# A change to a kernel

A Trainium2 kernel in raw Bass. Each change is traced through the code before it is run; then its result is given, and at the end why.

## The inputs

From the reference program:

~~~python
kernel_name = 'mk_conv_preact_d1_conv_nchw256_54c41c'
_drawn_inputs = setup_inputs
def setup_inputs(seed: int = 0):
    np.random.seed(seed)
    _w = jnp.asarray
    def _rec_inputs():
        import jax
        import jax.numpy as jnp
        _gk = jax.random.key(seed)
        x = -0.0003957 + 1 * jax.random.normal(jax.random.fold_in(_gk, 1), (64, 256, 28, 28), jnp.float32)
        return x
    x = _rec_inputs()
    def _L0_conv_setup():
        import jax, jax.numpy as jnp
        import numpy as np
        from jax import lax
        K = 8
        SCALE = 100.0
        @jax.custom_vjp
        def bin_w(x):
            return jnp.sign(x)
        def _bin_w_fwd(x):
            return (jnp.sign(x), None)
        def _bin_w_bwd(_, g):
            return (g,)
        bin_w.defvjp(_bin_w_fwd, _bin_w_bwd)
        @jax.custom_vjp
        def bin_a(x):
            return jnp.sign(x)
        def _bin_a_fwd(x):
            return (jnp.sign(x), x)
        def _bin_a_bwd(x, g):
            return (g * jnp.clip(2.0 - jnp.abs(2.0 * x), 0.0, None),)
        bin_a.defvjp(_bin_a_fwd, _bin_a_bwd)
        @jax.custom_vjp
        def sdp(m, z, rv):
            return (rv @ z)[0] + m
        def _sdp_fwd(m, z, rv):
            return ((rv @ z)[0] + m, rv)
        def _sdp_bwd(rv, g):
            grad_m = g
            grad_z = rv.T @ g[None, :] * np.sqrt(SCALE)
            return (grad_m, grad_z, jnp.zeros_like(rv))
        sdp.defvjp(_sdp_fwd, _sdp_bwd)
        def _forward(x, M, Z, alpha, rv):
            N = M.size
            m = M.reshape(N)
            z = Z.reshape(K, N)
            A = m * m + jnp.sum(z * z, axis=0) / SCALE
            inv = lax.rsqrt(A)
            m_used = m + lax.stop_gradient(m * inv - m)
            z_used = z + lax.stop_gradient(z * inv - z)
            w = sdp(m_used, z_used, rv)
            bw = bin_w(w).reshape(M.shape)
            ba = bin_a(x)
            out = lax.conv_general_dilated(ba, bw, window_strides=(1, 1), padding=((1, 1), (1, 1)), dimension_numbers=('NCHW', 'OIHW', 'NCHW'))
            return out * alpha
        key = jax.random.key(seed)
        k1, k2, k3, k4, k5 = jax.random.split(key, 5)
        x = jax.random.normal(k1, (64, 256, 28, 28), dtype=jnp.float32)
        M = jax.random.normal(k2, (256, 256, 3, 3), dtype=jnp.float32)
        Z = jax.random.normal(k3, (8, 256, 256, 3, 3), dtype=jnp.float32)
        alpha = jax.random.uniform(k4, (256, 1, 1), dtype=jnp.float32)
        rv = jax.random.normal(k5, (1, 8), dtype=jnp.float32) * np.float32(1.0 / np.sqrt(SCALE))
        return {'x': x, 'M': M, 'Z': Z, 'alpha': alpha, 'rv': rv}
    _L0_conv_all = _L0_conv_setup()
    _L0_conv_in = {k: v for k, v in _L0_conv_all.items() if k in ('M', 'Z', 'alpha', 'rv', )}
    del _L0_conv_all
    return {
        "x": x,
        "L0_conv_M": _L0_conv_in["M"],
        "L0_conv_Z": _L0_conv_in["Z"],
        "L0_conv_alpha": _L0_conv_in["alpha"],
        "L0_conv_rv": _L0_conv_in["rv"],
    }
def setup_inputs(seed=0):
    import zlib
    import numpy as np
    out = dict(_drawn_inputs(seed))
    spreads = {}
    factors = {}
    for name, (base, spread) in spreads.items():
        noise = np.random.default_rng([zlib.crc32(name.encode()), seed]).standard_normal(out[name].shape)
        drawn = base * np.exp(spread * noise) if base else spread * noise
        out[name] = jnp.asarray(drawn.astype(out[name].dtype))
    for name, factor in factors.items():
        out[name] = (out[name] * factor).astype(out[name].dtype)
    return out
~~~

## The kernel

This version passes the check below. Lines that stand in the diff are not repeated here, as marked.

~~~python
from contextlib import ExitStack
import concourse.bass as bass
from concourse import mybir
P = 128
ALU = mybir.AluOpType
ACT = mybir.ActivationFunctionType
BF16 = mybir.dt.bfloat16
F32 = mybir.dt.float32
GROUPS = 32
GN_EPS = 1e-5
Z_SCALE = 100.0
BODY = 8
LOAD_LEAD = 6
STAT_LEAD = 4
# ... lines 15 to 20 stand in the diff
    K, CO, CI, KH, KW = Z.shape
    HALVES = C // P
    assert HALVES == 2 and CO == C and CI == C and N % BODY == 0 and KH == 3 and KW == 3
    PIX = H * W
    TR = H // 2
# ... lines 26 to 37 stand in the diff
    out_v = out.rearrange("n (h p) a b -> n p h (a b)", p=P)
    z_v = Z.rearrange("k o i a b -> o k (i a b)")
    m_v = M.rearrange("o i a b -> o (i a b)")
    alpha_v = alpha.rearrange("(h p) a b -> h p (a b)", p=P)
    with ExitStack() as ctx:
        def sb(name, shape, dt):
            return ctx.enter_context(nc.sbuf_tensor(name, shape, dt))
        def psum(name, shape, dt):
            return ctx.enter_context(nc.psum_tensor(name, shape, dt))
        def sem(name):
            return ctx.enter_context(nc.semaphore(name))
        x_sb = sb("x_sb", [P, BODY, HALVES, PIX], F32)
# ... lines 50 to 64 stand in the diff
        alpha_sb = sb("alpha_sb", [P, HALVES], F32)
# ... lines 66 to 71 stand in the diff
        bn = sb("bn", [P, 2, 2, 6], F32)
        chan = sb("chan", [P, SMALL, 4], F32)
        grp = sb("grp", [P, SMALL, 4], F32)
# ... lines 75 to 81 stand in the diff
        odd_part = sb("odd_part", [P, 2, HALF_PIX], F32)
        even_ps = [psum(f"even_ps{i}", [P, 512], F32) for i in range(4)]
        odd_ps = [psum(f"odd_ps{i}", [P, 512], F32) for i in range(2)]
# ... lines 85 to 91 stand in the diff
        borders_zero = sem("borders_zero")
# ... lines 93 to 116 stand in the diff
        m2_done = sem("m2_done")
        m3_done = sem("m3_done")
        m0_done = sem("m0_done")
        m1_copied = sem("m1_copied")
        diff_done = sem("diff_done")
        odd_part_done = sem("odd_part_done")
        odd_out = sem("odd_out")
        even_out = sem("even_out")
        def need(eng, s, value):
            if not (isinstance(value, int) and value <= 0):
                eng.wait_ge(s, value)
        def rows_of(slot, h, parity):
            return x_sb[:, slot, h, :].rearrange("p (t r w) -> p t r w", r=2, w=W)[:, :, parity, :]
        block = ctx.enter_context(nc.Block())
        @block.sync
        def _(sp):
            sp.dma_start(rv_sb[:], rv.to_broadcast([P, K])).then_inc(consts_loaded, 16)
            for h in range(HALVES):
# ... lines 135 to 144 stand in the diff
                sp.dma_start(x_sb[:, s], x_v[i0 + s]).then_inc(x_loaded[s], 16)
            def store(i0, s):
                sp.wait_ge(odd_out, (i0 + s + 1) * HALVES)
                sp.wait_ge(even_out, (i0 + s + 1) * HALVES)
# ... lines 149 to 157 stand in the diff
                    store(i0, s)
                    t = s + LOAD_LEAD
                    if t < BODY:
                        load(i0, t, first)
                    elif not last:
                        load(i0 + BODY, t - BODY, False)
            body(0, True, False)
            with sp.Fori(BODY, N - 2 * BODY + 1, BODY) as i0:
                body(i0, False, False)
            body(N - BODY, False, True)
            for s in range(BODY):
# ... lines 169 to 185 stand in the diff
                need(pe, grp_copied, i)
                pe.matmul(grp_ps[:, 0:2], avg_sums[:], chan[:, k % SMALL, 0:2], start=True, stop=True)
                pe.matmul(grp_ps[:, 2:4], avg_means[:], chan[:, k % SMALL, 2:4], start=True, stop=True).then_inc(grp_done, 1)
            def product(bank, point, row0, step, s, h, start, stop):
                for ch in range(HALVES):
                    for kw in range(KW):
                        e = points[:, s % SMALL, ch, row0:row0 + step * (TR - 1) + 1:step, kw:kw + W]
                        mm = pe.matmul(bank[:, 0:HALF_PIX], u[:, ch, point, kw, h * P:(h + 1) * P], e,
                                       start=start and ch == 0 and kw == 0,
                                       stop=stop and ch == HALVES - 1 and kw == KW - 1, skip_group_check=True)
                return mm
            def finish(t, k):
                s, h = divmod(k, HALVES)
                need(pe, odd_out, t - 1)
# ... lines 200 to 210 stand in the diff
                    i, t = i0 + s, i0 * HALVES + k
                    if h == 0:
                        pe.wait_ge(points_done, (i + 1) * 3)
                    need(pe, even_out, t - 3)
                    product(even_ps[k % 4], 1, E12, 1, s, h, True, False).then_inc(m1_done, 1)
                    if not (first and k == 0):
                        finish(t - 1, (k - 1) % (BODY * HALVES))
                    pe.wait_ge(m1_copied, t + 1)
                    product(even_ps[k % 4], 2, E12 + TR, 1, s, h, False, False).then_inc(m2_done, 1)
                    if h == 0 and not (last and s + GROUP_LEAD >= BODY):
                        group(i + GROUP_LEAD, s + GROUP_LEAD)
            body(0, True, False)
            with pe.Fori(BODY, N - 2 * BODY + 1, BODY) as i0:
                body(i0, False, False)
            body(N - BODY, False, True)
            finish(TILES - 1, BODY * HALVES - 1)
# ... lines 227 to 253 stand in the diff
            def sums(i0, s):
                act.wait_ge(x_loaded[s], (i0 + BODY) * 2)
                need(act, act_sums_done, (i0 + s) * 2)
                nc.scalar.activation(unread[:, 0], x_sb[:, s, 0], ACT.Copy,
                                     accum_out=chan[:, s % SMALL, 0:1]).then_inc(act_sums_done, 1)
                nc.scalar.activation(unread[:, 1], x_sb[:, s, 0], ACT.Square,
                                     accum_out=chan[:, s % SMALL, 1:2]).then_inc(act_sums_done, 1)
            def copy_group(i, s):
                act.wait_ge(grp_done, i + 1)
# ... lines 263 to 296 stand in the diff
                    if s + ahead < BODY or not last:
                        f(i0 + s + ahead, (s + ahead) % BODY)
                for k in range(BODY * HALVES):
                    s, h = divmod(k, HALVES)
                    t = i0 * HALVES + k
                    act.wait_ge(m1_done, t + 1)
                    need(act, diff_done, t - 1)
                    nc.scalar.activation(m1_two[:, k % 2], even_ps[k % 4][:, 0:HALF_PIX], ACT.Copy,
                                         scale=alpha_two[:, h:h + 1]).then_inc(m1_copied, 1)
                    if h == 0:
                        lead(deviation, s, SIGN_LEAD)
                        if s + STAT_LEAD < BODY:
                            sums(i0, s + STAT_LEAD)
                        elif not last:
                            sums(i0 + BODY, s + STAT_LEAD - BODY)
                    else:
                        lead(copy_group, s, GROUP_LEAD)
                        lead(image_signs, s, SIGN_LEAD)
            body(0, True, False)
            with act.Fori(BODY, N - 2 * BODY + 1, BODY) as i0:
                body(i0, False, False)
            body(N - BODY, False, True)
        @block.gpsimd
        def _(pool):
            made = [0]
            def after(ins):
                made[0] += 1
                ins.then_inc(const_step, 1)
                pool.wait_ge(const_step, made[0])
# ... lines 326 to 331 stand in the diff
                after(nc.gpsimd.affine_select(out=v, in_=v, compare_op=ALU.is_ge, fill=0.0, base=0,
                                              pattern=[[-CPG, P // CPG], [0, CPG]], channel_multiplier=1))
                after(nc.gpsimd.affine_select(out=v, in_=v, compare_op=ALU.is_ge, fill=0.0, base=CPG - 1,
                                              pattern=[[CPG, P // CPG], [0, CPG]], channel_multiplier=-1))
            nc.gpsimd.memset(signs[:], 0.0).then_inc(borders_zero, 1)
            steps = [0]
            def then(ins):
# ... lines 339 to 365 stand in the diff
                n = i * 2 + steps[0]
                mean = grp[:, k, 0:4:2]
                nc.gpsimd.tensor_tensor(mean_sq[:, k], mean, mean, ALU.mult).then_inc(pool_step, 1)
                pool.wait_ge(pool_step, n + 1)
                nc.gpsimd.tensor_tensor(var[:, k], grp[:, k, 1:4:2], mean_sq[:, k], ALU.subtract).then_inc(pool_step, 1)
                pool.wait_ge(pool_step, n + 2)
                if between:
                    between()
                nc.gpsimd.tensor_scalar(var_eps[:, k], var[:, k], 0.0, GN_EPS, ALU.max, ALU.add).then_inc(var_done, 1)
            def odd(t, k):
                s, h = divmod(k, HALVES)
                v = odd_part[:, k % 2].rearrange("p (a b) -> p a b", b=W)
                pool.wait_ge(diff_done, t + 1)
                nc.gpsimd.tensor_tensor(v, v, rows_of(s, h, 1), ALU.add).then_inc(odd_part_done, 1)
            for s in range(GROUP_LEAD):
                variance(s, s)
            def body(i0, first, last):
                for k in range(BODY * HALVES):
                    s, h = divmod(k, HALVES)
                    def odd_before():
                        if not (first and k == 0):
                            odd(i0 * HALVES + k - 1, (k - 1) % (BODY * HALVES))
                    if h == 1 and (s + GROUP_LEAD < BODY or not last):
                        variance(i0 + s + GROUP_LEAD, (s + GROUP_LEAD) % BODY, odd_before)
                    else:
                        odd_before()
            body(0, True, False)
            with pool.Fori(BODY, N - 2 * BODY + 1, BODY) as i0:
                body(i0, False, False)
            body(N - BODY, False, True)
            odd(TILES - 1, BODY * HALVES - 1)
        @block.vector
        def _(dve):
            steps = [0]
            def then(ins):
                steps[0] += 1
                ins.then_inc(dve_step, 1)
                dve.wait_ge(dve_step, steps[0])
            dve.wait_ge(consts_loaded, 16 * (1 + HALVES))
# ... lines 405 to 440 stand in the diff
                if first_output:
                    first_output()
                nc.vector.bn_aggr(chan[:, k, 2:4], bn[:, b].rearrange("p c k -> p (c k)")).then_inc(dve_step, 1)
                dve.wait_ge(dve_step, n + 3)
                if second_output:
                    second_output()
# ... lines 447 to 460 stand in the diff
                sg = signs[:, s % 2]
                pt = points[:, s % SMALL]
                nc.vector.tensor_tensor(pt[:, :, 0:H].rearrange("p h a b -> p h (a b)"), sg[:, :, 0:H * PW],
                                        sg[:, :, 2 * PW:(H + 2) * PW], ALU.subtract).then_inc(points_done, 1)
                pairs = sg[:, :, PW:(H + 1) * PW].rearrange("p h (t r b) -> p h t r b", r=2, b=PW)
                r1, r2 = pairs[:, :, :, 0], pairs[:, :, :, 1]
                nc.vector.tensor_tensor(pt[:, :, E12:E12 + TR], r1, r2, ALU.add).then_inc(points_done, 1)
                nc.vector.tensor_tensor(pt[:, :, E12 + TR:PROWS], r2, r1, ALU.subtract).then_inc(points_done, 1)
            def diff(t, k):
                h = k % HALVES
                dve.wait_ge(m2_done, t + 1)
                dve.wait_ge(m1_copied, t + 1)
                nc.vector.scalar_tensor_tensor(out=odd_part[:, k % 2], in0=even_ps[k % 4][:, 0:HALF_PIX],
                                               scalar=alpha_neg[:, h:h + 1], in1=m1_two[:, k % 2],
                                               op0=ALU.mult, op1=ALU.add).then_inc(diff_done, 1)
            def odd_output(t, k):
                s, h = divmod(k, HALVES)
                dve.wait_ge(m3_done, t + 1)
                dve.wait_ge(odd_part_done, t + 1)
                nc.vector.scalar_tensor_tensor(
                    out=rows_of(s, h, 1), in0=odd_ps[k % 2][:, 0:HALF_PIX].rearrange("p (a b) -> p a b", b=W),
                    scalar=alpha_sb[:, h:h + 1], in1=odd_part[:, k % 2].rearrange("p (a b) -> p a b", b=W),
                    op0=ALU.mult, op1=ALU.add).then_inc(odd_out, 1)
            def even_output(t, k):
                s, h = divmod(k, HALVES)
                dve.wait_ge(m0_done, t + 1)
                nc.vector.scalar_tensor_tensor(
# ... lines 488 to 498 stand in the diff
                    s, h = divmod(k, HALVES)
                    t = i0 * HALVES + k
                    if not (first and k == 0):
                        diff(t - 1, (k - 1) % (BODY * HALVES))
                    if h == 0:
# ... lines 504 to 510 stand in the diff
                        sums(i, (s + STAT_LEAD) % BODY, lambda: odd_output(*before), lambda: even_output(*before))
                    elif not (first and k == 0):
                        odd_output(*before)
                        even_output(*before)
            body(0, True, False)
            with dve.Fori(BODY, N - 2 * BODY + 1, BODY) as i0:
                body(i0, False, False)
            body(N - BODY, False, True)
            diff(TILES - 1, BODY * HALVES - 1)
            odd_output(TILES - 1, BODY * HALVES - 1)
            even_output(TILES - 1, BODY * HALVES - 1)
_INS = ['x', 'L0_conv_M', 'L0_conv_Z', 'L0_conv_alpha', 'L0_conv_rv']
def kernel(**inputs):
    import numpy as _np
    import concourse.bacc as _bacc
    from concourse import mybir as _mybir
    from concourse.bass_utils import run_bass_kernel_spmd as _run
    nc = _bacc.Bacc("TRN2", target_bir_lowering=False, num_devices=1)
    arrays, args = {}, []
    for name in _INS:
        a = _np.ascontiguousarray(inputs[name])
        arrays[f"in_{name}_dram"] = a
        args.append(nc.dram_tensor(f"in_{name}_dram", a.shape, _mybir.dt.from_np(a.dtype), kind="ExternalInput").ap())
    args.append(nc.dram_tensor("out_0_dram", inputs["x"].shape, _mybir.dt.float32, kind="ExternalOutput").ap())
    conv_preact(nc, *args)
    r = _run(nc, [arrays], core_ids=[0])
    return r.results[0]["out_0_dram"]
~~~

## The check

Each version is built for the chip and then run in the instruction-level simulator with its race detector on. The run must end, and the outputs must be finite and agree with the reference within bounds. A version can fail by a data race, a semaphore race, a deadlock, NaN or inf, wrong values, a read of memory that it has not written, or a refusal by the build. The simulator fills memory that was never written with NaN and refuses most reads of bytes that still belong to an earlier tile.

## Change 1, to the kernel above

~~~diff
--- before.py
+++ after.py
@@ -15,6 +15,9 @@
 GROUP_LEAD = 3
 SIGN_LEAD = 2
 POINT_LEAD = 1
+ZR = 4
+SQ = 2
+QR = 4
 SMALL = 4
 def conv_preact(nc, x, M, Z, alpha, rv, out):
     N, C, H, W = x.shape
@@ -26,12 +29,16 @@
     HALF_PIX = TR * W
     PH, PW = H + 2, W + 2
     TAPS = KH * KW
-    CB = 64
+    CB = 32
     CHUNKS_PER_HALF = CI // CB
     CHUNKS = HALVES * CHUNKS_PER_HALF
     CW = CB * TAPS
     CPG = C // GROUPS
     TILES = N * HALVES
+    PARTS = CHUNKS_PER_HALF // HALVES
+    INV_LAG = 1
+    SIGN_LAG = 3
+    CONST_STEPS = 3 * 2 + 2 * 3
     E12 = H
     PROWS = H + 2 * TR
     x_v = x.rearrange("n (h p) a b -> n p h (a b)", p=P)
@@ -50,15 +57,13 @@
         signs = sb("signs", [P, 2, HALVES, PH * PW], BF16)
         points = sb("points", [P, SMALL, HALVES, PROWS, PW], BF16)
         u = sb("u", [P, HALVES, 4, KW, CO], BF16)
-        z_sb = sb("z_sb", [P, 2, K, CW], F32)
-        m_sb = sb("m_sb", [P, 2, CW], F32)
-        z_sq = sb("z_sq", [P, K, CW], F32)
-        m_sq = sb("m_sq", [P, 2, CW], F32)
-        a_sum = sb("a_sum", [P, 2, CW], F32)
-        root = sb("root", [P, 2, CW], F32)
-        inv = sb("inv", [P, CW], F32)
-        q = sb("q", [P, 2, CW], F32)
-        w_sign = sb("w_sign", [P, 2, 2 * CW], BF16)
+        z_sb = sb("z_sb", [P, ZR, K, CW], F32)
+        m_sb = sb("m_sb", [P, ZR, CW], F32)
+        z_sq = sb("z_sq", [P, SQ, K, CW], F32)
+        m_sq = sb("m_sq", [P, SQ, CW], F32)
+        inv = sb("inv", [P, QR, CW], F32)
+        q = sb("q", [P, QR, CW], F32)
+        w_sign = sb("w_sign", [P, 2, PARTS * CW], BF16)
         g_half = sb("g_half", [P, 2, KH, P], BF16)
         g_sum = sb("g_sum", [P, 2, P], BF16)
         rv_sb = sb("rv_sb", [P, K], F32)
@@ -66,6 +71,8 @@
         alpha_neg = sb("alpha_neg", [P, HALVES], F32)
         alpha_two = sb("alpha_two", [P, HALVES], F32)
         ident = sb("ident", [P, P], BF16)
+        one = sb("one", [P, P], F32)
+        hundredth = sb("hundredth", [P, P], F32)
         avg_sums = sb("avg_sums", [P, P], F32)
         avg_means = sb("avg_means", [P, P], F32)
         unread = sb("unread", [P, 2, PIX], BF16)
@@ -75,7 +82,6 @@
         mean_sq = sb("mean_sq", [P, SMALL, 2], F32)
         var = sb("var", [P, SMALL, 2], F32)
         var_eps = sb("var_eps", [P, SMALL, 2], F32)
-        std = sb("std", [P, SMALL, 2], F32)
         rstd = sb("rstd", [P, SMALL, 2], F32)
         shift = sb("shift", [P, SMALL, 2], F32)
         m1_two = sb("m1_two", [P, 2, HALF_PIX], F32)
@@ -85,7 +91,7 @@
         grp_ps = psum("grp_ps", [P, 512], F32)
         wt_ps = psum("wt_ps", [P, 1024], BF16)
         consts_loaded = sem("consts_loaded")
-        z_loaded = [sem(f"z_loaded{i}") for i in range(2)]
+        z_loaded = [sem(f"z_loaded{i}") for i in range(ZR)]
         x_loaded = [sem(f"x_loaded{i}") for i in range(BODY)]
         stored = [sem(f"stored{i}") for i in range(BODY)]
         const_step = sem("const_step")
@@ -93,24 +99,25 @@
         alpha_ready = sem("alpha_ready")
         pool_step = sem("pool_step")
         dve_step = sem("dve_step")
-        squares_done = sem("squares_done")
-        sq_sum_done = sem("sq_sum_done")
+        z_squares_done = sem("z_squares_done")
+        m_squares_done = sem("m_squares_done")
+        fold_done = sem("fold_done")
         q_done = sem("q_done")
         a_done = sem("a_done")
-        root_done = sem("root_done")
+        inv_done = sem("inv_done")
         w_done = sem("w_done")
         w_sign_done = sem("w_sign_done")
         wt_done = sem("wt_done")
         g_done = sem("g_done")
+        g_half_done = sem("g_half_done")
         u_done = sem("u_done")
         act_sums_done = sem("act_sums_done")
         dve_sums_done = sem("dve_sums_done")
         grp_done = sem("grp_done")
         grp_copied = sem("grp_copied")
         var_done = sem("var_done")
-        std_done = sem("std_done")
-        rstd_step = sem("rstd_step")
         rstd_done = sem("rstd_done")
+        shift_done = sem("shift_done")
         signs_done = sem("signs_done")
         points_done = sem("points_done")
         m1_done = sem("m1_done")
@@ -135,10 +142,11 @@
                 sp.dma_start(alpha_sb[:, h:h + 1], alpha_v[h]).then_inc(consts_loaded, 16)
             def load_chunk(c):
                 h, b = divmod(c, CHUNKS_PER_HALF)
-                need(sp, q_done, c - 1)
-                need(sp, squares_done, 2 * (c - 1))
-                sp.dma_start(z_sb[:, c % 2], z_v[h * P:(h + 1) * P, :, b * CW:(b + 1) * CW]).then_inc(z_loaded[c % 2], 16)
-                sp.dma_start(m_sb[:, c % 2], m_v[h * P:(h + 1) * P, b * CW:(b + 1) * CW]).then_inc(z_loaded[c % 2], 16)
+                need(sp, q_done, c - ZR + 1)
+                need(sp, z_squares_done, c - ZR + 1)
+                need(sp, m_squares_done, c - ZR + 1)
+                sp.dma_start(z_sb[:, c % ZR], z_v[h * P:(h + 1) * P, :, b * CW:(b + 1) * CW]).then_inc(z_loaded[c % ZR], 16)
+                sp.dma_start(m_sb[:, c % ZR], m_v[h * P:(h + 1) * P, b * CW:(b + 1) * CW]).then_inc(z_loaded[c % ZR], 16)
             def load(i0, s, first):
                 if not first:
                     sp.wait_ge(stored[s], i0 * 2)
@@ -149,9 +157,9 @@
                 sp.dma_start(out_v[i0 + s], x_sb[:, s]).then_inc(stored[s], 16)
             for c in range(CHUNKS):
                 load_chunk(c)
-                if c >= CHUNKS - STAT_LEAD:
-                    load(0, c - (CHUNKS - STAT_LEAD), True)
-            for s in range(STAT_LEAD, LOAD_LEAD):
+                if c in (CHUNKS - 5, CHUNKS - 3):
+                    load(0, (c - (CHUNKS - 5)) // 2, True)
+            for s in range(2, LOAD_LEAD):
                 load(0, s, True)
             def body(i0, first, last):
                 for s in range(BODY):
@@ -169,17 +177,23 @@
                 sp.wait_ge(stored[s], 16 * (N // BODY))
         @block.tensor
         def _(pe):
-            def transpose_weights():
-                pe.wait_ge(const_step, 8)
-                for g in range(HALVES * HALVES):
-                    pe.wait_ge(w_sign_done, 2 * (g + 1))
-                    v = w_sign[:, g % 2].rearrange("p (i a b) -> p a b i", a=KH, b=KW)
-                    for kw in range(KW):
-                        r = g * KW + kw
-                        need(pe, g_done, 3 * r)
-                        for kh in range(KH):
-                            mm = pe.transpose(wt_ps[:, kh * P:(kh + 1) * P], v[:, kh, kw, :], ident[:])
-                        mm.then_inc(wt_done, 1)
+            def chunk_a(c):
+                pe.wait_ge(fold_done, c + 1)
+                need(pe, inv_done, c - 3)
+                for k in range(K // 2):
+                    pe.matmul(even_ps[c % 4][:, 0:CW], hundredth[:], z_sq[:, c % SQ, k], start=k == 0, stop=False)
+                pe.wait_ge(m_squares_done, c + 1)
+                pe.matmul(even_ps[c % 4][:, 0:CW], one[:], m_sq[:, c % SQ], start=False, stop=True).then_inc(a_done, 1)
+            def transpose_weights(g):
+                pe.wait_ge(w_sign_done, PARTS * (g + 1))
+                v = w_sign[:, g % 2].rearrange("p (i a b) -> p a b i", a=KH, b=KW)
+                for kw in range(KW):
+                    r = g * KW + kw
+                    need(pe, g_done, 2 * r)
+                    need(pe, g_half_done, r)
+                    for kh in range(KH):
+                        mm = pe.transpose(wt_ps[:, kh * P:(kh + 1) * P], v[:, kh, kw, :], ident[:])
+                    mm.then_inc(wt_done, 1)
             def group(i, k):
                 pe.wait_ge(act_sums_done, 2 * (i + 1))
                 pe.wait_ge(dve_sums_done, i + 1)
@@ -200,11 +214,18 @@
                 product(odd_ps[k % 2], 3, 1, 2, s, h, True, True).then_inc(m3_done, 1)
                 pe.wait_ge(diff_done, t + 1)
                 product(even_ps[k % 4], 0, 0, 2, s, h, False, True).then_inc(m0_done, 1)
-            transpose_weights()
-            for i in range(GROUP_LEAD):
+            pe.wait_ge(const_step, CONST_STEPS)
+            for c in range(CHUNKS + SIGN_LAG):
+                if c < CHUNKS:
+                    chunk_a(c)
+                if c >= SIGN_LAG and c % PARTS == SIGN_LAG - 1 and c >= PARTS + SIGN_LAG - 1:
+                    transpose_weights((c - SIGN_LAG + 1) // PARTS - 1)
+                if c == CHUNKS - 1:
+                    group(0, 0)
+            for i in range(1, GROUP_LEAD):
                 group(i, i)
             pe.wait_ge(u_done, 2 * HALVES * HALVES * KW)
-            pe.wait_ge(g_done, 3 * HALVES * HALVES * KW)
+            pe.wait_ge(g_done, 2 * HALVES * HALVES * KW)
             def body(i0, first, last):
                 for k in range(BODY * HALVES):
                     s, h = divmod(k, HALVES)
@@ -227,27 +248,24 @@
         @block.scalar
         def _(act):
             def chunk_squares(c):
-                act.wait_ge(z_loaded[c % 2], 32 * (c // 2 + 1))
-                need(act, a_done, c)
-                nc.scalar.activation(z_sq[:], z_sb[:, c % 2], ACT.Square).then_inc(squares_done, 1)
-                nc.scalar.activation(m_sq[:, c % 2], m_sb[:, c % 2], ACT.Square).then_inc(squares_done, 1)
-            def chunk_root(c):
+                act.wait_ge(z_loaded[c % ZR], 32 * (c // ZR + 1))
+                need(act, a_done, c - SQ + 1)
+                nc.scalar.activation(z_sq[:, c % SQ], z_sb[:, c % ZR], ACT.Square).then_inc(z_squares_done, 1)
+            def chunk_inv(c):
                 act.wait_ge(a_done, c + 1)
-                need(act, w_done, c - 1)
-                nc.scalar.activation(root[:, c % 2], a_sum[:, c % 2], ACT.Sqrt).then_inc(root_done, 1)
+                need(act, w_done, c - QR + 1)
+                nc.scalar.activation(inv[:, c % QR], even_ps[c % 4][:, 0:CW],
+                                     ACT.Abs_reciprocal_sqrt).then_inc(inv_done, 1)
             def chunk_sign(c):
                 act.wait_ge(w_done, c + 1)
-                g = c // 2
+                g, part = divmod(c, PARTS)
                 need(act, wt_done, KW * (g - 1))
-                nc.scalar.activation(w_sign[:, g % 2, (c % 2) * CW:(c % 2 + 1) * CW], q[:, c % 2],
+                nc.scalar.activation(w_sign[:, g % 2, part * CW:(part + 1) * CW], q[:, c % QR],
                                      ACT.Sign).then_inc(w_sign_done, 1)
             def copy_taps(r):
                 g, kw = divmod(r, KW)
                 h, ch = divmod(g, HALVES)
-                act.wait_ge(wt_done, r + 1)
-                need(act, u_done, 2 * (r - 1))
-                nc.scalar.activation(g_half[:, r % 2], wt_ps[:, 0:KH * P].rearrange("p (a o) -> p a o", o=P),
-                                     ACT.Copy, scale=0.5).then_inc(g_done, 1)
+                act.wait_ge(g_half_done, r + 1)
                 nc.scalar.activation(u[:, ch, 0, kw, h * P:(h + 1) * P], wt_ps[:, 0:P], ACT.Copy).then_inc(g_done, 1)
                 nc.scalar.activation(u[:, ch, 3, kw, h * P:(h + 1) * P], wt_ps[:, 2 * P:3 * P],
                                      ACT.Copy, scale=-1.0).then_inc(g_done, 1)
@@ -263,34 +281,40 @@
                 nc.scalar.activation(grp[:, s % SMALL], grp_ps[:, 0:4], ACT.Copy).then_inc(grp_copied, 1)
             def deviation(i, s):
                 act.wait_ge(var_done, i + 1)
-                nc.scalar.activation(std[:, s % SMALL], var_eps[:, s % SMALL], ACT.Sqrt).then_inc(std_done, 1)
+                nc.scalar.activation(rstd[:, s % SMALL], var_eps[:, s % SMALL],
+                                     ACT.Abs_reciprocal_sqrt).then_inc(rstd_done, 1)
             def image_signs(i, s):
-                act.wait_ge(rstd_done, i + 1)
+                act.wait_ge(shift_done, i + 1)
                 need(act, points_done, 3 * (i - 1))
                 for h in range(HALVES):
                     o = signs[:, s % 2, h].rearrange("p (a b) -> p a b", b=PW)[:, 1:H + 1, 1:W + 1]
                     nc.scalar.activation(o, x_sb[:, s, h].rearrange("p (a b) -> p a b", b=W), ACT.Sign,
                                          bias=shift[:, s % SMALL, h:h + 1],
                                          scale=rstd[:, s % SMALL, h:h + 1]).then_inc(signs_done, 1)
-            for c in range(CHUNKS + 2):
+            for c in range(CHUNKS + SIGN_LAG):
                 if c < CHUNKS:
                     chunk_squares(c)
-                if 1 <= c <= CHUNKS:
-                    chunk_root(c - 1)
-                if c >= 2:
-                    chunk_sign(c - 2)
-                    if c % 2 == 1:
+                if INV_LAG <= c < CHUNKS + INV_LAG:
+                    chunk_inv(c - INV_LAG)
+                if c >= SIGN_LAG:
+                    chunk_sign(c - SIGN_LAG)
+                    if c % PARTS == SIGN_LAG - 1:
                         for kw in range(KW):
-                            copy_taps((c - 3) // 2 * KW + kw)
-            for s in range(STAT_LEAD):
+                            copy_taps(((c - SIGN_LAG + 1) // PARTS - 1) * KW + kw)
+                if c == CHUNKS - 2:
+                    sums(0, 0)
+                if c == CHUNKS - 1:
+                    sums(0, 1)
+            copy_group(0, 0)
+            deviation(0, 0)
+            act.wait_ge(borders_zero, 1)
+            image_signs(0, 0)
+            for s in range(2, STAT_LEAD):
                 sums(0, s)
-            for s in range(GROUP_LEAD):
+            for s in range(1, GROUP_LEAD):
                 copy_group(s, s)
-            for s in range(SIGN_LEAD):
-                deviation(s, s)
-            act.wait_ge(borders_zero, 1)
-            for s in range(SIGN_LEAD):
-                image_signs(s, s)
+            deviation(1, 1)
+            image_signs(1, 1)
             act.wait_ge(alpha_ready, 2)
             def body(i0, first, last):
                 def lead(f, s, ahead, groups=False):
@@ -326,6 +350,10 @@
             after(nc.gpsimd.memset(ident[:], 0.0))
             after(nc.gpsimd.affine_select(out=ident[:], in_=ident[:], compare_op=ALU.not_equal, fill=1.0, base=0,
                                           pattern=[[-1, P]], channel_multiplier=1))
+            for diag, value in ((one, 1.0), (hundredth, 1.0 / Z_SCALE)):
+                after(nc.gpsimd.memset(diag[:], 0.0))
+                after(nc.gpsimd.affine_select(out=diag[:], in_=diag[:], compare_op=ALU.not_equal, fill=value, base=0,
+                                              pattern=[[-1, P]], channel_multiplier=1))
             for avg, value in ((avg_sums, 1.0 / (CPG * PIX)), (avg_means, 1.0 / CPG)):
                 v = avg[:].rearrange("p (g c) -> p g c", c=CPG)
                 after(nc.gpsimd.memset(avg[:], value))
@@ -339,27 +367,28 @@
                 steps[0] += 1
                 ins.then_inc(pool_step, 1)
                 pool.wait_ge(pool_step, steps[0])
-            def chunk_sum(c):
-                pool.wait_ge(squares_done, 2 * (c + 1))
-                k = K // 2
-                while k > 1:
-                    then(nc.gpsimd.tensor_tensor(z_sq[:, 0:k], z_sq[:, 0:k], z_sq[:, k:2 * k], ALU.add))
-                    k //= 2
-                nc.gpsimd.tensor_tensor(z_sq[:, 0], z_sq[:, 0], z_sq[:, 1], ALU.add).then_inc(sq_sum_done, 1)
+            def chunk_fold(c):
+                pool.wait_ge(z_loaded[c % ZR], 32 * (c // ZR + 1))
+                need(pool, a_done, c - SQ + 1)
+                nc.gpsimd.tensor_tensor(m_sq[:, c % SQ], m_sb[:, c % ZR], m_sb[:, c % ZR],
+                                        ALU.mult).then_inc(m_squares_done, 1)
+                pool.wait_ge(z_squares_done, c + 1)
+                nc.gpsimd.tensor_tensor(z_sq[:, c % SQ, 0:K // 2], z_sq[:, c % SQ, 0:K // 2],
+                                        z_sq[:, c % SQ, K // 2:K], ALU.add).then_inc(fold_done, 1)
             def combine_taps(r):
                 g, kw = divmod(r, KW)
                 h, ch = divmod(g, HALVES)
-                pool.wait_ge(g_done, 3 * r + 1)
+                pool.wait_ge(g_half_done, r + 1)
                 then(nc.gpsimd.tensor_tensor(g_sum[:, r % 2], g_half[:, r % 2, 0], g_half[:, r % 2, 2], ALU.add))
                 for point, op in ((1, ALU.add), (2, ALU.subtract)):
                     nc.gpsimd.tensor_tensor(u[:, ch, point, kw, h * P:(h + 1) * P], g_sum[:, r % 2],
                                             g_half[:, r % 2, 1], op).then_inc(u_done, 1)
-            for c in range(CHUNKS + 3):
+            for c in range(CHUNKS + SIGN_LAG):
                 if c < CHUNKS:
-                    chunk_sum(c)
-                if c >= 3 and c % 2 == 1:
+                    chunk_fold(c)
+                if c >= SIGN_LAG and c % PARTS == SIGN_LAG - 1:
                     for kw in range(KW):
-                        combine_taps((c - 3) // 2 * KW + kw)
+                        combine_taps(((c - SIGN_LAG + 1) // PARTS - 1) * KW + kw)
             def variance(i, s, between=None):
                 pool.wait_ge(grp_copied, i + 1)
                 k = s % SMALL
@@ -405,36 +434,28 @@
             nc.vector.tensor_scalar(alpha_neg[:], alpha_sb[:], -1.0, None, ALU.mult).then_inc(alpha_ready, 1)
             nc.vector.tensor_scalar(alpha_two[:], alpha_sb[:], 2.0, None, ALU.mult).then_inc(alpha_ready, 1)
             def chunk_q(c):
-                dve.wait_ge(z_loaded[c % 2], 32 * (c // 2 + 1))
-                need(dve, w_sign_done, c - 1)
+                dve.wait_ge(z_loaded[c % ZR], 32 * (c // ZR + 1))
+                need(dve, w_sign_done, c - QR + 1)
                 for k in range(K):
                     ins = nc.vector.scalar_tensor_tensor(
-                        out=q[:, c % 2], in0=z_sb[:, c % 2, k], scalar=rv_sb[:, k:k + 1],
-                        in1=m_sb[:, c % 2] if k == 0 else q[:, c % 2], op0=ALU.mult, op1=ALU.add)
+                        out=q[:, c % QR], in0=z_sb[:, c % ZR, k], scalar=rv_sb[:, k:k + 1],
+                        in1=m_sb[:, c % ZR] if k == 0 else q[:, c % QR], op0=ALU.mult, op1=ALU.add)
                     if k < K - 1:
                         then(ins)
                 ins.then_inc(q_done, 1)
-            def chunk_a(c):
-                dve.wait_ge(sq_sum_done, c + 1)
-                need(dve, root_done, c - 1)
-                nc.vector.scalar_tensor_tensor(out=a_sum[:, c % 2], in0=z_sq[:, 0], scalar=1.0 / Z_SCALE,
-                                               in1=m_sq[:, c % 2], op0=ALU.mult, op1=ALU.add).then_inc(a_done, 1)
             def chunk_w(c):
-                dve.wait_ge(root_done, c + 1)
-                then(nc.vector.reciprocal(inv[:], root[:, c % 2]))
+                dve.wait_ge(inv_done, c + 1)
                 dve.wait_ge(q_done, c + 1)
-                nc.vector.tensor_tensor(q[:, c % 2], q[:, c % 2], inv[:], ALU.mult).then_inc(w_done, 1)
-            for c in range(CHUNKS + 1):
-                if c >= 1:
-                    chunk_a(c - 1)
-                if c < CHUNKS:
-                    chunk_q(c)
-                if c >= 1:
-                    chunk_w(c - 1)
+                nc.vector.tensor_tensor(q[:, c % QR], q[:, c % QR], inv[:, c % QR], ALU.mult).then_inc(w_done, 1)
+            def halve_taps(r):
+                dve.wait_ge(wt_done, r + 1)
+                need(dve, u_done, 2 * (r - 1))
+                nc.vector.tensor_scalar(g_half[:, r % 2].rearrange("p a o -> p (a o)"), wt_ps[:, 0:KH * P],
+                                        0.5, None, ALU.mult).then_inc(g_half_done, 1)
             def sums(i0, s, first_output=None, second_output=None):
                 dve.wait_ge(x_loaded[s], (i0 + BODY) * 2)
                 b, k = s % 2, s % SMALL
-                n = (i0 + s) * 3 + steps_images
+                n = (i0 + s) * 3 + (K - 1) * CHUNKS
                 for c in range(2):
                     nc.vector.bn_stats(bn[:, b, c], x_sb[:, s, 1, c * HALF_PIX:(c + 1) * HALF_PIX]).then_inc(dve_step, 1)
                 dve.wait_ge(dve_step, n + 2)
@@ -447,14 +468,11 @@
                 nc.vector.scalar_tensor_tensor(out=chan[:, k, 3:4], in0=chan[:, k, 2:3],
                                                scalar=chan[:, k, 2:3], in1=chan[:, k, 3:4],
                                                op0=ALU.mult, op1=ALU.add).then_inc(dve_sums_done, 1)
-            steps_images = steps[0]
-            def reciprocal_std(i, s):
-                dve.wait_ge(std_done, i + 1)
+            def negative_mean(i, s):
+                dve.wait_ge(rstd_done, i + 1)
                 k = s % SMALL
-                nc.vector.reciprocal(rstd[:, k], std[:, k]).then_inc(rstd_step, 1)
-                dve.wait_ge(rstd_step, i + 1)
                 nc.vector.scalar_tensor_tensor(out=shift[:, k], in0=grp[:, k, 0:4:2], scalar=-1.0,
-                                               in1=rstd[:, k], op0=ALU.mult, op1=ALU.mult).then_inc(rstd_done, 1)
+                                               in1=rstd[:, k], op0=ALU.mult, op1=ALU.mult).then_inc(shift_done, 1)
             def image_points(i, s):
                 dve.wait_ge(signs_done, HALVES * (i + 1))
                 need(dve, m0_done, HALVES * (i - SMALL + 1))
@@ -488,11 +506,23 @@
                     out=rows_of(s, h, 0), in0=even_ps[k % 4][:, 0:HALF_PIX].rearrange("p (a b) -> p a b", b=W),
                     scalar=alpha_sb[:, h:h + 1], in1=rows_of(s, h, 0),
                     op0=ALU.mult, op1=ALU.add).then_inc(even_out, 1)
-            for s in range(STAT_LEAD):
+            for c in range(CHUNKS + SIGN_LAG):
+                if c < CHUNKS:
+                    chunk_q(c)
+                if c >= SIGN_LAG - 1 and c - SIGN_LAG + 1 < CHUNKS:
+                    chunk_w(c - SIGN_LAG + 1)
+                if c >= SIGN_LAG and c % PARTS == SIGN_LAG - 1:
+                    for kw in range(KW):
+                        halve_taps(((c - SIGN_LAG + 1) // PARTS - 1) * KW + kw)
+                if c == CHUNKS - 2:
+                    sums(0, 0)
+                if c == CHUNKS - 1:
+                    sums(0, 1)
+            negative_mean(0, 0)
+            image_points(0, 0)
+            for s in range(2, STAT_LEAD):
                 sums(0, s)
-            for s in range(SIGN_LEAD):
-                reciprocal_std(s, s)
-            image_points(0, 0)
+            negative_mean(1, 1)
             dve.wait_ge(alpha_ready, 2)
             def body(i0, first, last):
                 for k in range(BODY * HALVES):
@@ -504,7 +534,7 @@
                         if s + POINT_LEAD < BODY or not last:
                             image_points(i0 + s + POINT_LEAD, (s + POINT_LEAD) % BODY)
                         if s + SIGN_LEAD < BODY or not last:
-                            reciprocal_std(i0 + s + SIGN_LEAD, (s + SIGN_LEAD) % BODY)
+                            negative_mean(i0 + s + SIGN_LEAD, (s + SIGN_LEAD) % BODY)
                     before = (t - 1, (k - 1) % (BODY * HALVES))
                     if h == 1 and (s + STAT_LEAD < BODY or not last):
                         i = i0 if s + STAT_LEAD < BODY else i0 + BODY
~~~

### Trace

1. The diff in order.
 - Constants ZR=4, SQ=2, QR=4. CB goes 64 to 32, and PARTS, INV_LAG, SIGN_LAG and CONST_STEPS are new.
 - SBUF: z_sb, m_sb, z_sq, m_sq, inv, q and w_sign are resized; a_sum, root and std are removed; `one` and `hundredth` are added.
 - Semaphores: z_loaded becomes four; z_squares_done, m_squares_done, fold_done, inv_done, g_half_done and shift_done are new.
 - sync: chunk loads wait on three counts; x loads move to c = 11 and 13.
 - tensor: chunk_a becomes matmuls into even_ps; transposes interleave; group(0, 0) moves early.
 - scalar: chunk_inv, chunk_sign, copy_taps without the half copy, deviation straight to rstd, sums(0,0) and sums(0,1) inside the loop.
 - gpsimd: two diagonals, chunk_fold, combine_taps on g_half_done.
 - vector: chunk_q on four slots, halve_taps, a new `n` in sums, negative_mean, and sums(0,0) and sums(0,1) inside the chunk loop.

2. Sizes. CHUNKS_PER_HALF = 256 // 32 = 8, CHUNKS = 16, CW = 32*9 = 288, PARTS = 4. z_sb is 4*8*288*4 = 36864 bytes, the same as the old 2*8*576*4. z_sq stays 18432. The large tiles total about 187000 bytes against roughly 212992 usable, so space is no issue. PSUM stays at 4+2+1+1 = 8 banks, and 288 fp32 columns fit one bank.

3. Are the chunk slots recycled safely? `need(sp, q_done, c - ZR + 1)` at c=4 asks for 1, so chunk 0 has been read by chunk_q. The same holds for z_squares_done (ACT's read of z_sb) and m_squares_done (Pool's read of m_sb). Each z_loaded semaphore gets two DMAs of 16, and every reader waits for the full 32*(c//4+1). The reload for c+4 starts only after all three readers passed their waits, so increments of different rounds do not mix.

4. PE constants: does CONST_STEPS match? `after` runs 2 for ident, 4 for the two diagonals and 6 for avg_sums and avg_means, which is 12 = 3*2 + 2*3. Both diagonals are written by Pool before PE reads them.

5. chunk_a: `need(pe, inv_done, c - 3)` at c=4 asks for 1, so ACT has finished reading even_ps[0] before it is rewritten. fold_done ≥ c+1 covers z_sq[:, c%2, 0:4]; m_squares_done covers m_sq. Only k=0 starts the group, and a_done sits on the last matmul; the Trainium skill's tensor page says matmuls complete in program order. ACT and Pool refill z_sq and m_sq after a_done ≥ c-1, which at c=2 is 1, so chunk 0 is consumed. No gap there.

6. inv, q and w_sign: chunk_inv waits w_done ≥ c-3, chunk_q waits w_sign_done ≥ c-3, and chunk_sign waits wt_done ≥ 3*(g-1). At c=8, g=2, it waits for 3, so g=0 has been transposed out of slot 0. Each covers a slot four chunks or two groups old.

7. wt_ps has two reading engines, DVE (halve_taps) and ACT (copy_taps). Could they meet in one bank? ACT waits g_half_done ≥ r+1, after DVE has read. PE rewrites only after g_done ≥ 2r and g_half_done ≥ r. DVE's next read needs the next wt_done. The three are serialized. g_half slots are guarded by u_done ≥ 2*(r-1).

8. Loop triggers: c % 4 == 2 with c ≥ 3 gives c = 6, 10, 14, 18 on ACT, Pool and DVE. PE's extra bound c ≥ 6 gives the same four, and (c-2)//4 - 1 gives g = 0, 1, 2, 3. The engines agree.

9. DVE's shared counter dve_step. `then` does `steps[0] += 1`, increments dve_step and waits for steps[0]. In chunk_q, `if k < K - 1: then(ins)` runs it 7 times per chunk. The last instruction goes to q_done. chunk_w and halve_taps do not touch dve_step.

10. Chunk 0 ends with dve_step = 7, chunk 1 with 14, a middle chunk 7 with 56. At c=14, chunk_q(14) ends with 15*7 = 105.

11. On that same trip, after chunk_w(12) and halve_taps for g=2, comes `if c == CHUNKS - 2: sums(0, 0)`. Does its base agree with 105? The line is `n = (i0 + s) * 3 + (K - 1) * CHUNKS`, which is 0 + 7*16 = 112. The old form used steps_images, captured after all chunk work, with the first sums later still. The new formula likewise assumes all 16 chunks are behind it, but here chunk_q(15) has not run.

12. Follow it. Two bn_stats each increment dve_step, so it reaches 107. Then `dve.wait_ge(dve_step, n + 2)` asks for 114. The only writers of dve_step are `then` and sums, both on DVE's own queue behind this wait. The missing 7 increments belong to chunk_q(15), issued at c=15 after the wait. Nothing else can raise the count, so DVE stops.

13. Could `i0` or `s` make the base smaller? The call passes literal 0, 0, so no. Could an earlier use of `then` on DVE have added 7? steps starts at [0], and alpha_neg and alpha_two use alpha_ready. So the shortfall is exactly 7.

14. Does DVE reach that point at all? It needs inv_done ≥ 13 for chunk_w(12), z_loaded for chunk 14, and x_loaded[0] = 16 from the load at c=11. Its w_sign_done ≥ 11 comes from ACT's chunk_sign(10), which needs w_done ≥ 11 from an earlier DVE trip. halve_taps for g=2 needs wt_done 7 to 9, which follows w_sign_done ≥ 12; chunk_sign(11) is at ACT's c=14 after chunk_inv(13), whose a_done ≥ 14 depends on PE, Pool and ACT only. PE reaches the g=2 transposes at its c=14 after chunk_a(14), which needs ACT's chunk_squares(14), issued earlier in the same ACT trip. All progress, so DVE arrives.

15. After the stop, q_done stays at 15 and dve_sums_done at 0. PE blocks in group(0, 0) on `pe.wait_ge(dve_sums_done, i + 1)`. ACT and Pool then starve, and sync blocks in its first store because odd_out never rises.

16. Remaining places. deviation writes rstd, negative_mean waits rstd_done and raises shift_done, and image_signs waits shift_done, so both scale and bias are ready. borders_zero precedes image_signs(0, 0). Abs_reciprocal_sqrt feeds only positive scale factors into a sign; whether the builder has that function cannot be settled from the lines, and no page lists it.

17. Weighing: no unordered access was found before c=14. The wait for 114 with only 107 available is certain on every schedule, and it precedes any output. The forecast is a hang on the vector queue.

Verdict before the run: it deadlocks (chance of passing: 3 in 100).

### Result

The version deadlocked.

~~~text
DeadlockException: Deadlock detected!
simulate(): machine quiescent with 27 timeline(s) still parked — deadlock:
  core 0 I-130: parked on SemWait { wait: SyncWait { sync_type: semaphore, id: 154, ant_name: Some("odd_out"), wait_mode: sem_ge_imm, wait_value: Some(2), wait_reg: None }, receive_overhead_ns: 0 }
  core 0 I-2281: parked on SemWait { wait: SyncWait { sync_type: semaphore, id: 132, ant_name: Some("w_done"), wait_mode: sem_ge_imm, wait_value: Some(14), wait_reg: None }, receive_overhead_ns: 4 }
  core 0 I-2978: parked on SemWait { wait: SyncWait { sync_type: semaphore, id: 136, ant_name: Some("g_half_done"), wait_mode: sem_ge_imm, wait_value: Some(10), wait_reg: None }, receive_overhead_ns: 35 }
[cut]
~~~

## Trying a fix

Steps 9 to 13 found it: at c=14 `sums(0, 0)` waits for dve_step 114 with 107 available. The message fits: chunk_sign(13) is parked on w_done 14, combine_taps(9) on g_half_done 10, and the first store on odd_out 2. The list is cut. The repair must run `sums` after chunk_q(15).

~~~diff
--- before.py
+++ after.py
@@ -515,7 +515,6 @@
                     for kw in range(KW):
                         halve_taps(((c - SIGN_LAG + 1) // PARTS - 1) * KW + kw)
-                if c == CHUNKS - 2:
+                if c == CHUNKS - 1:
                     sums(0, 0)
-                if c == CHUNKS - 1:
                     sums(0, 1)
             negative_mean(0, 0)
~~~

At c=15 all sixteen chunk_q calls have brought dve_step to 112, so the two calls wait for 114, 115, 117 and 118, each reachable and exact. No later `then` runs, so its counts stay true as well. PE's group(0, 0) waits for dve_sums_done, but trip 15 on DVE needs only inv_done 14 and w_sign_done 12, which come earlier. The remaining risk is a fault beyond the old stop, such as the new reciprocal square root's values. Chance of passing: 89 in 100.

The patched version passed the check.

The patched version passed, so the base 112 is right once `chunk_q(15)` has run; the patched version was not run on a chip. The patch cures the fault and gives up the placing of `sums(0, 0)` at c = 14. The cause's "must" is too strong: a separate counter would serve. "needs only inv_done 14 and w_sign_done 12" is false: trip 15 also waits for `z_loaded[3]`, `q_done`, `x_loaded[0]` and `x_loaded[1]`.

## Why change 1 failed

The deciding rule, from the code, is that a wait cannot be met by increments queued behind it on the only engine that makes them. Before the change, `steps_images` was captured after the whole chunk loop, and the first `sums` call came later still, so the base was always reached. A chip would hang too, by the same arithmetic (not run).

The trace in hindsight. The forecast of a hang was right. Steps 9 to 12 decided it, and recounted they hold. Step 14's "DVE arrives" agrees with the message, whose printed part does not show the wait on `dve_step` itself. Step 15 has `q_done` at 15, which also holds.

One clause is false: step 14 says that `a_done` ≥ 14 depends on PE, Pool and ACT only. It also depends on sync's load of chunk 13, which waits for `q_done` ≥ 10, and on `g_half_done` for PE's earlier transposes, both from DVE. Those come from earlier DVE trips, so the step's conclusion stands.

Step 16 left `ACT.Abs_reciprocal_sqrt` open; the patched version keeps it and passes, which settles the builder's and simulator's acceptance only.

To carry over. When work that waits on a shared step counter is moved into the loop that feeds that counter, a base that is the total over all trips is not reached until the last trip's feeding steps have run. A new base alone would not be enough here: the three increments of `sums(0, 0)` would bring `dve_step` to 108, and the first waits of `chunk_q(15)`, from 106 on, would pass early. Keep the moved work behind the last feeding step, as the patch does, give it its own counter, or recompute the later waits too.
